# A change to a kernel

A Trainium2 kernel in Tile for eight cores. Each change is traced through the code before it is run; then its result is given, and at the end why.

## The inputs

From the reference program:

~~~python
kernel_name = 'mk_seq_postln_d1_jaxref_r4_859797'
~~~

The reference program's inputs, by name, type and shape, before any split over the cores:

~~~text
L0_attn_x: bfloat16 [2, 1024, 512]
L0_attn_Wq: bfloat16 [512, 512]
L0_attn_bq: bfloat16 [512]
L0_attn_Wk: bfloat16 [128, 512]
L0_attn_bk: bfloat16 [128]
L0_attn_Wv: bfloat16 [128, 512]
L0_attn_bv: bfloat16 [128]
L0_attn_Wo: bfloat16 [512, 512]
L0_attn_bo: bfloat16 [512]
L0_ffn_gate_w: bfloat16 [1408, 512]
L0_ffn_up_w: bfloat16 [1408, 512]
L0_ffn_down_w: bfloat16 [512, 1408]
L0_ffn_gate_s: bfloat16 [1408]
L0_ffn_up_s: bfloat16 [1408]
L0_ffn_down_s: bfloat16 [512]
~~~

## The kernel

This version passes the check below. Parts that the changes do not touch are left out, as marked.

~~~python
from collections import deque
import numpy as np
import concourse.bass as bass
import concourse.tile as tile
from concourse import mybir
from concourse.libnrt import PhysicalAddress, get_dma_mask_from_physical, logical_to_physical_core_id
F32 = mybir.dt.float32
BF = mybir.dt.bfloat16
FH = mybir.dt.float16
U32 = mybir.dt.uint32
I32 = mybir.dt.int32
AF = mybir.ActivationFunctionType
OP = mybir.AluOpType
AX = mybir.AxisListType
P = 128
D = 512
# ... lines 17 to 19 left out
QW = 0.4
def input_shard_spec():
    return {"L0_attn_x": ("core_a", None, None)}
def _tables():
    inv = 1.0 / 10000.0 ** (np.arange(0, 16, 2, dtype=np.float32) / np.float32(16))
    ang = np.arange(SEQ, dtype=np.float32)[:, None] * inv[None, :].astype(np.float32)
# ... lines 26 to 29 left out
def kernel(tc, ins, outs):
# ... lines 31 to 33 left out
    rope_d = nc.inline_tensor(_tables(), name="rope_tab")
    id_d = nc.inline_tensor(np.eye(P, dtype=np.float16), name="ident_tab")
    from contextlib import ExitStack
    with ExitStack() as es, nc.allow_low_precision(reason="bf16 and fp16 operands"), nc.allow_non_contiguous_dma(reason="broadcast rows"):
        con = es.enter_context(tc.sbuf_pool(name="con", bufs=1))
# ... lines 39 to 46 stand in the diff
        wvT = con.tile([P, 4, 128], BF, name="wvT")
        wqT = [con.tile([P, 4, 256], BF, name=f"wqT{h}") for h in range(2)]
        woT = con.tile([P, 4, D], BF, name="woT")
        gT = con.tile([P, 4, INTER], BF, name="gT")
        uT = con.tile([P, 4, INTER], BF, name="uT")
        dT = con.tile([P, NI, D], BF, name="dT")
        xT0 = [con.tile([P, 4, 256], BF, name=f"xT0{j}") for j in range(2)]
        xT1 = con.tile([P, 4, 512], BF, name="xT1")
        xoT = [con.tile([P, 4, P], BF, name=f"xoT{t}") for t in range(2)]
        xown = [con.tile([P, D], BF, name=f"xown{t}") for t in range(2)]
        xob = [con.tile([P, D], BF, name=f"xob{t}") for t in range(2)]
        csq = con.tile([P, 2, 2, 16], F32, name="csq")
        cs = con.tile([P, 8, 2, 16], F32, name="cs")
        idh = con.tile([P, P], FH, name="idh")
        idb = con.tile([P, P], BF, name="idb")
        brow = con.tile([P, 768], BF, name="brow")
        bo_b = con.tile([P, D], BF, name="bo_b")
# ... lines 64 to 68 left out
        qB = con.tile([P, 256], F32, name="qB")
        ds_b = con.tile([P, D], BF, name="ds_b")
        dsh = con.tile([P, D], BF, name="dsh")
        Kn = [con.tile([P, 4, 2, 4, 32], FH, name=f"Kn{u}") for u in range(2)]
        Vn = [con.tile([P, 4, 8, 32], BF, name=f"Vn{u}") for u in range(2)]
        Qn = [con.tile([P, 2, 4, 4, 32], FH, name=f"Qn{t}") for t in range(2)]
        Qt = [con.tile([P, 2, 4, 32], FH, name=f"Qt{t}") for t in range(2)]
        KT = [con.tile([P, 2, 256], FH, name=f"KT{u}") for u in range(4)]
        QT = [[con.tile([P, 4, P], FH, name=f"QT{t}{g}") for g in range(2)] for t in range(2)]
        SUM = con.tile([P, 2, 2, 16], F32, name="SUM")
        onat = [con.tile([P, D], BF, name=f"onat{t}") for t in range(2)]
        n2 = [con.tile([P, 32], F32, name=f"n2_{t}") for t in range(2)]
        top = [con.tile([P, 1], F32, name=f"top_{t}") for t in range(2)]
        oh = [con.tile([P, 32], F32, name=f"oh_{t}") for t in range(2)]
        noh = [con.tile([P, 32], F32, name=f"noh_{t}") for t in range(2)]
        otop = [con.tile([P, D], BF, name=f"otop{t}") for t in range(2)]
        gath = [con.tile([P, 7, D], BF, name=f"gath{t}") for t in range(2)]
        x1c = [con.tile([P, D], BF, name=f"x1c{t}") for t in range(2)]
        z20 = con.tile([P, D], F32, name="z20")
        oT1 = con.tile([P, 4, P], BF, name="oT1")
# ... lines 89 to 91 left out
        flag = con.tile([1, 1], I32, name="flag")
        res = [con.tile([P, D], BF, name=f"res{t}") for t in range(2)]
        ms = es.enter_context(tc.manual_schedule())
# ... lines 95 to 100 left out
        nc.scalar.dma_start(csq[:].rearrange("p t c d -> p (t c d)"), rope_d[:, bass.ds(blk * 2, 2), :].rearrange("p t f -> p (t f)"))
# ... lines 102 to 108 left out
        nc.gpsimd.dma_start(brow[0:1, 0:512], ins["L0_attn_bq"][:].unsqueeze(0))
        nc.gpsimd.dma_start(brow[0:1, 512:640], ins["L0_attn_bk"][:].unsqueeze(0))
        nc.gpsimd.dma_start(brow[0:1, 640:768], ins["L0_attn_bv"][:].unsqueeze(0))
        nc.sync.dma_start_transpose(gT[:], ins["L0_ffn_gate_w"][:, :])
        nc.sync.dma_start(gs_b[:], ins["L0_ffn_gate_s"][:].unsqueeze(0).to_broadcast([P, INTER]))
        nc.sync.dma_start_transpose(uT[:], ins["L0_ffn_up_w"][:, :])
        nc.sync.dma_start(us_b[:], ins["L0_ffn_up_s"][:].unsqueeze(0).to_broadcast([P, INTER]))
        nc.sync.dma_start_transpose(dT[:], ins["L0_ffn_down_w"][:, :])
        nc.sync.dma_start(ds_b[:], ins["L0_ffn_down_s"][:].unsqueeze(0).to_broadcast([P, D]))
        nc.sync.dma_start(bo_b[:], ins["L0_attn_bo"][:].unsqueeze(0).to_broadcast([P, D]))
# ... lines 119 to 125 left out
        nc.vector.memset(Kn[0][:, :, :, :, 17:18], 64.0)
        nc.vector.memset(Qn[0][:], 0.0)
        nc.gpsimd.memset(Vn[0][:], 1.0)
        nc.gpsimd.memset(mhalf[:], -0.5)
# ... lines 130 to 135 stand in the diff
            for d in rhs.shape[1:]:
                n *= d
            cols[0] += n
            nc.tensor.matmul(out, lhsT=lhsT, rhs=rhs, start=start, stop=stop, **kw)
        def tr(out, in_, ident):
            cols[0] += P
            nc.tensor.transpose(out, in_, ident)
        def kv_mm(u, ps, h, tiles=(0, 1, 2, 3)):
            w = wkT if h == 0 else wvT
            for n, i in enumerate(tiles):
                xs = xT1[:, :, i * P : (i + 1) * P] if u else xT0[i // 2][:, :, (i % 2) * P : (i % 2 + 1) * P]
                for kt in range(4):
                    mm(ps[:, n, :], xs[:, kt, :], w[:, kt, :], kt == 0, False)
                mm(ps[:, n, :], ones[:], brow[:, 512 + h * 128 : 640 + h * 128], False, True)
        def v_copy(u, ps, eng):
            eng(Vn[u][:, :, :, 0:16], ps[:].rearrange("p t (h d) -> p t h d", d=16))
        def k_rope(u, ps, i0=0, n=4, between=None):
            kin = ps.rearrange("p t (h d) -> p t h d", d=16)
# ... lines 154 to 166 stand in the diff
                    tr(pt[:, gg, i, :], Kn[u][:, i0 + i, gg].rearrange("p j d -> p (j d)"), idh[:])
        def k_copy(u, pt, eng):
            eng(KT[u][:].rearrange("p g (t k) -> p g t k", k=P), pt)
# ... lines 170 to 176 stand in the diff
            mm(ps, ones[:], brow[:, gg * 256 : (gg + 1) * 256], False, True)
        def q_rope(t, gg, src):
# ... lines 179 to 208 stand in the diff
                nc.tensor.matmul(
                    s[:, i, :],
                    lhsT=KT[c // 2][32 * j : 32 * j + 32, gg, (c % 2) * P : (c % 2 + 1) * P],
# ... lines 212 to 229 stand in the diff
                nc.tensor.matmul(
                    o[32 * j : 32 * j + 32, :],
                    lhsT=Vn[c // 4][:, c % 4, gg * 4 + j, :],
# ... lines 233 to 409 stand in the diff
                nc.scalar.activation(y[:], lv[:], AF.Exp, scale=-0.5)
                return mv, y, nm
            y = wk.tile([P, 1], F32, name="rs_y")
            v = wk.tile([P, 1], F32, name="rs_v")
            nc.gpsimd.tensor_scalar(v[:], mv[:, 1:2], 1e-5, None, OP.add)
# ... lines 415 to 449 stand in the diff
                pg = ps_m.tile([P, 4, P], F32, tag="m", name="psg")
                pu = ps_m.tile([P, 4, P], F32, tag="m", name="psu")
                for (pw, w) in ((pg, gT), (pu, uT)):
                    for i in range(n):
                        for kt in range(4):
                            mm(pw[:, i, :], w[:, kt, (i0 + i) * P : (i0 + i + 1) * P], x1T[:, kt, :], (kt == 0), (kt == 3))
                            if kt % 2 == 1:
                                yield 0
# ... lines 458 to 464 stand in the diff
                mm(pf[:], hT[:, i, :], dT[:, i, :], False, (i == NI - 1))
                yield 0
            nc.scalar.copy(z2, pf[:])
            yield 0
        def safe_rows(t):
            sm = SUM[:, t].rearrange("p g h -> p (g h)")
            ge = wk.tile([P, 32], F32, name="okge")
            nc.gpsimd.tensor_scalar(ge[:], sm, 1e-30, None, OP.is_ge)
            if t == 0:
                nc.gpsimd.tensor_tensor(ge[:], ge[:], noh[0][:], OP.mult)
            le = wk.tile([P, 32], F32, name="okle")
            nc.gpsimd.tensor_scalar(le[:], sm, 1e34, None, OP.is_le)
            nc.gpsimd.tensor_tensor(okb[:, t, :], ge[:], le[:], OP.mult)
        def gen_safe0():
            safe_rows(0)
            yield 0
        def gen_ot1():
# ... lines 482 to 488 stand in the diff
                nc.gpsimd.tensor_tensor(xob[t][:], xown[t][:], bo_b[:], OP.add)
            for kt in range(4):
                nc.gpsimd.tensor_tensor(gT[:, kt, :], gT[:, kt, :], gs_b[:], OP.mult)
            for kt in range(4):
                nc.gpsimd.tensor_tensor(uT[:, kt, :], uT[:, kt, :], us_b[:], OP.mult)
            nc.gpsimd.tensor_scalar(dsh[:], ds_b[:], 0.5, None, OP.mult)
            for i in range(NI):
                nc.gpsimd.tensor_tensor(dT[:, i, :], dT[:, i, :], dsh[:], OP.mult)
            for t in range(2):
                nc.gpsimd.memset(gath[t][:], 0.0)
        nc.vector.tensor_copy(idb[:], idh[:])
        wt = ps_s.tile([P, 2, 512], F32, tag="sa", name="pswarm")
        def dummy(n):
# ... lines 502 to 508 stand in the diff
        dummy(6)
        ptx = ps_m.tile([P, 4, P], BF, tag="m", name="psx0")
        x_tr(0, ptx[:])
        dummy(2)
        psqa = ps_o.tile([P, 512], F32, tag="o", name="psqa")
        psqb = ps_s.tile([P, 2, 512], F32, tag="sb", name="psqb")
        q_mm(0, 0, psqa[:, 0:256])
        w_tr(wkT, wkn)
        q_mm(0, 1, psqb[:, 0, 0:256])
        q_rope(0, 0, psqa[:, 0:256])
        sq0 = wk.tile([P, 2, 4, 4, 16], F32, name="sq0")
        nc.scalar.copy(qB[:], psqb[:, 0, 0:256])
        for gg, src in ((1, qB[:]), (0, psqa[:, 0:256])):
            nc.scalar.activation(sq0[:, gg].rearrange("p r j d -> p j r d"), src.rearrange("p (j r d) -> p j r d", r=4, d=16), AF.Square)
        nc.scalar.dma_start(xown[1][:], xr[bass.ds(blk * 2 + 1, 1), :, :].rearrange("a p d -> p (a d)"))
        def n2_half(gg):
            nc.vector.tensor_reduce(n2[0][:, gg * 16 : gg * 16 + 16], sq0[:, gg].rearrange("p r j d -> p (r j) d"), AX.X, OP.add)
# ... lines 526 to 530 left out
        nc.gpsimd.memset(Qt[0][:], 0.0)
        nc.gpsimd.memset(Qn[1][:], 0.0)
        nc.gpsimd.memset(Qt[1][:], 0.0)
        dummy(2)
        pka = ps_m.tile([P, 2, 128], F32, tag="m", name="psk0a")
        kv_mm(0, pka, 0, (0, 1))
        k_rope(0, pka[:], 0, 2, lambda: n2_half(0))
        pkb = ps_m.tile([P, 2, 128], F32, tag="m", name="psk0b")
# ... lines 539 to 545 stand in the diff
        ptq = ps_o.tile([P, 4, P], FH, tag="o", name="psqt0")
        q_tr(0, 0, ptq)
        q_copy(0, 0, ptq[:], nc.vector.tensor_copy)
        pv0 = ps_m.tile([P, 4, 128], F32, tag="m", name="psv0")
        kv_mm(0, pv0[:, 0:2], 1, (0, 1))
# ... lines 551 to 612 stand in the diff
            c0 = cols[0]
# ... lines 614 to 621 stand in the diff
            zh = z1[h][:, 0, 0:256]
            mm(zh, idb[:], xob[1][:, h * 256 : (h + 1) * 256], True, False)
            for kt in range(2):
                mm(zh, oT1[:, kt, :], woT[:, kt, h * 256 : (h + 1) * 256], False, False)
        pt = ps_o.tile([P, 4, 4, 32], BF, tag="o", name="psob")
        for r in range(4):
            tr(pt[:, r].rearrange("p j d -> p (j d)"), obt[:, r * P : (r + 1) * P], idb[:])
        rec = wk.tile([P, 4, 4], F32, name="recf")
        nc.vector.reciprocal(rec[:], pt[:, :, :, 16])
        nc.vector.tensor_tensor(
            onat[1][:, 256:512].rearrange("p (j r d) -> p r j d", r=4, d=16), pt[:, :, :, 0:16],
            rec[:].unsqueeze(3).to_broadcast([P, 4, 4, 16]), OP.mult)
        nc.vector.tensor_copy(SUM[:, 1, 1, :].rearrange("p (r j) -> p r j", r=4), pt[:, :, :, 16])
        safe_rows(1)
        fill(1800)
        pt = ps_o.tile([P, 2, P], BF, tag="o", name="psot1")
        for kt in range(2):
            tr(pt[:, kt, :], onat[1][:, (kt + 2) * P : (kt + 3) * P], idb[:])
        nc.scalar.copy(oT1[:, 2:4, :], pt[:])
        nc.scalar.preload_act_table_set("natural_log_exp_and_others")
        fill(600)
        for h in range(2):
            for kt in (2, 3):
                mm(z1[h][:, 0, 0:256], oT1[:, kt, :], woT[:, kt, h * 256 : (h + 1) * 256], False, kt == 3)
        def ln_halves(dst, zs, mv, y, nm):
            nmy = wk.tile([P, 1], F32, name="nmy")
            nc.scalar.activation(nmy[:], nm[:], AF.Identity, scale=y[:])
            nc.scalar.activation(dst[:, 256:512], zs[1], AF.Identity, bias=nmy[:], scale=y[:])
            ln_apply(dst[:, 0:256], zs[0], mv, y)
        zs = [z1[h][:, 0, 0:256] for h in range(2)]
        stats = ln_stats(zs, "act")
        pc = ps_o.tile([1, 64], F32, tag="o", name="pscnt")
        nc.tensor.matmul(pc[:], lhsT=warm[:, 0:1], rhs=okb[:].rearrange("p t h -> p (t h)"), start=True, stop=True)
        nc.vector.tensor_reduce(flag[:], pc[:], AX.X, OP.add)
        ln_halves(x1c[1], zs, *stats)
        nc.scalar.preload_act_table_set("silu_and_others")
        fill(3000)
        x1T = wk.tile([P, 4, P], BF, name="x1T")
        trans4(x1T[:], x1c[1])
# ... lines 661 to 667 stand in the diff
        def proj(pw, w, i0, n):
            for i in range(n):
                for kt in range(4):
                    mm(pw[:, i, :], w[:, kt, (i0 + i) * P : (i0 + i + 1) * P], x1T[:, kt, :], (kt == 0), (kt == 3))
        sgs = []
        for (i0, n), pg in zip(chunks, pgs):
            proj(pg, gT, i0, n)
            sg = wk.tile([P, 4, P], F32, name="sg", bufs=3)
            nc.scalar.activation(sg[:, 0:n], pg[:, 0:n], AF.Silu)
            sgs.append(sg)
            if i0 == 0:
                lnorm(res[0][:], z20[:])
        nc.scalar.preload_act_table_set("natural_log_exp_and_others")
        for (i0, n), pu, sg in zip(chunks, pus, sgs):
            proj(pu, uT, i0, n)
            nc.vector.scalar_tensor_tensor(hT[:, i0 : i0 + n, :], sg[:, 0:n], 2.0, pu[:, 0:n], OP.mult, OP.mult)
        pf = [ps_m.tile([P, 256], F32, tag="m", name="psf") for h in range(2)]
        for h in range(2):
            mm(pf[h][:], idb[:], x1c[1][:, h * 256 : (h + 1) * 256], True, False)
            for i in range(8):
                mm(pf[h][:], hT[:, i, :], dT[:, i, h * 256 : (h + 1) * 256], False, False)
        for h in range(2):
            for i in range(8, NI):
                mm(pf[h][:], hT[:, i, :], dT[:, i, h * 256 : (h + 1) * 256], False, i == NI - 1)
# ... lines 692 to 694 left out
        with tc.If(good < P * 63):
            for t in range(2):
                nc.vector.memset(qheads(t)[:, :, 16:18], 0.0)
                mxs = wk.tile([P, 32, 2], F32, name="mxs")
                for rnd in range(2):
                    for gg in range(2):
                        pt = ps_m.tile([P, 4, P], FH, tag="m", name="psqf")
                        q_tr(t, gg, pt)
                        q_copy(t, gg, pt[:], nc.vector.tensor_copy)
                    if rnd == 1:
                        break
                    for gg in range(2):
                        for r in range(4):
                            for j in range(4):
                                for h in range(2):
                                    ps = ps_m.tile([P, 512], F32, tag="m", name="psmx")
                                    for i in range(2):
                                        nc.tensor.matmul(
                                            ps[:, i * 256 : (i + 1) * 256],
# ... lines 714 to 718 left out
                                    nc.vector.tensor_reduce(mxs[:, k, h : h + 1], ps[:], AX.X, OP.max)
                    mneg = wk.tile([P, 32], F32, name="mneg")
                    nc.vector.tensor_tensor(mneg[:], mxs[:, :, 0], mxs[:, :, 1], OP.max)
                    nc.vector.tensor_scalar(mneg[:], mneg[:], -1.0, None, OP.mult)
                    nc.vector.tensor_scalar(qheads(t)[:, :, 17:18], mneg[:].unsqueeze(2), 1.0 / 64, None, OP.mult)
                    nc.vector.scalar_tensor_tensor(qheads(t)[:, :, 16:17], qheads(t)[:, :, 17:18], -64.0, mneg[:].unsqueeze(2), OP.mult, OP.add)
# ... lines 725 to 733 stand in the diff
                        pass
                for g in (gen_ln1(t), gen_ffn(t, z20[:])):
                    for _ in g:
                        pass
                rs = wk.tile([P, D], BF, name="rs")
                lnorm(rs[:], z20[:], "dve")
# ... lines 740 to 761 left out
~~~

## The check

Each version is built for the chip and then run in the instruction-level simulator with its race detector on. The run must end, and the outputs must be finite and agree with the reference within bounds. A version can fail by a data race, a semaphore race, a deadlock, NaN or inf, wrong values, a read of memory that it has not written, or a refusal by the build. The simulator fills memory that was never written with NaN and refuses most reads of bytes that still belong to an earlier tile. Tile gives a tile its slot at its first write; tiles of one tag take their slots in the order in which the code first writes them, while other ready work may be reordered; a deadlock over slots is found when the kernel is built. The race detector takes semaphore waits and drains, with what follows from them, as order. Queue order serves between TensorE's matmuls and transposes, except in the row-tile case below; on another engine it does not order a compute instruction's write after an earlier compute instruction's read, whatever the distance. It also counts as data races, when nothing orders them, two engines on one PSUM bank and 32-partition quadrant, reads included; two matmuls from different row tiles of one tiling mode into one bank and quadrant; and two Pool instructions in which different Q7 cores both read or both write the same 16 partitions, the cores being counted from each operand's start partition. A wait on an engine's compute instruction covers its earlier compute instructions. Most reads of SBUF or PSUM bytes last written under another tensor's name are refused, padding included.

## Change 1, to the kernel above

~~~diff
--- before.py
+++ after.py
@@ -39,8 +39,8 @@
         wk = es.enter_context(tc.sbuf_pool(name="wk", bufs=2))
         pp = es.enter_context(tc.sbuf_pool(name="pp", bufs=8))
         ps_s = es.enter_context(tc.psum_pool(name="ps_s", bufs=1))
-        ps_o = es.enter_context(tc.psum_pool(name="ps_o", bufs=1))
-        ps_m = es.enter_context(tc.psum_pool(name="ps_m", bufs=3))
+        ps_o = es.enter_context(tc.psum_pool(name="ps_o", bufs=2))
+        ps_m = es.enter_context(tc.psum_pool(name="ps_m", bufs=2))
         wkT = con.tile([P, 4, 128], BF, name="wkT")
         wkn = con.tile([P, D], BF, name="wkn")
         wvn = con.tile([P, D], BF, name="wvn")
@@ -130,6 +130,23 @@
         nc.gpsimd.memset(eps[:], 1e-5)
         junk = wk.tile([P, 1], BF, name="junk")
         nc.scalar.activation(junk[:], warm[:, 0:1], AF.Exp)
+        now = [0.0]
+        dve_end = [0.0]
+        class Dve:
+            def __getattr__(self, name):
+                op = getattr(nc.vector, name)
+                def call(*a, **k):
+                    src = a[1] if len(a) > 1 and hasattr(a[1], "dtype") else a[0]
+                    n = 1
+                    for d in src.shape[1:]:
+                        n *= d
+                    wide = src.dtype in (F32, U32, I32)
+                    dve_end[0] = max(dve_end[0], now[0] + 500) + n * (1.05 if wide else 0.55) + 130 + (64 if n > 64 else 0)
+                    return op(*a, **k)
+                return call
+        dve = Dve()
+        def after_dve(more=0):
+            return dve_end[0] + 250 + more
         cols = [0]
         def mm(out, lhsT, rhs, start, stop, **kw):
             n = 1
@@ -154,13 +171,13 @@
             ct = cs[:, 4 * u + i0 : 4 * u + i0 + n]
             t1 = wk.tile([P, 4, 8, 16], FH, name="t1")[:, 0:n]
             t2 = wk.tile([P, 4, 8, 16], FH, name="t2")[:, 0:n]
-            nc.vector.tensor_tensor(t2[:, :, :, 0:8], kin[:, :, :, 8:16], ct[:, :, 1, 0:8].unsqueeze(2).to_broadcast([P, n, 8, 8]), OP.mult)
-            nc.vector.tensor_tensor(t2[:, :, :, 8:16], kin[:, :, :, 0:8], ct[:, :, 1, 8:16].unsqueeze(2).to_broadcast([P, n, 8, 8]), OP.mult)
-            nc.vector.tensor_tensor(t1, kin, ct[:, :, 0].unsqueeze(2).to_broadcast([P, n, 8, 16]), OP.mult)
+            dve.tensor_tensor(t2[:, :, :, 0:8], kin[:, :, :, 8:16], ct[:, :, 1, 0:8].unsqueeze(2).to_broadcast([P, n, 8, 8]), OP.mult)
+            dve.tensor_tensor(t2[:, :, :, 8:16], kin[:, :, :, 0:8], ct[:, :, 1, 8:16].unsqueeze(2).to_broadcast([P, n, 8, 8]), OP.mult)
+            dve.tensor_tensor(t1, kin, ct[:, :, 0].unsqueeze(2).to_broadcast([P, n, 8, 16]), OP.mult)
             if between:
                 between()
             kout = Kn[u][:, i0 : i0 + n].rearrange("p t g j d -> p t (g j) d")[:, :, :, 0:16]
-            nc.vector.tensor_tensor(kout, t1, t2, OP.add)
+            dve.tensor_tensor(kout, t1, t2, OP.add)
         def k_tr(u, i0, pt):
             for i in range(2):
                 for gg in range(2):
@@ -170,7 +187,7 @@
         def x_tr(t, pt):
             for kt in range(4):
                 tr(pt[:, kt, :], xown[t][:, kt * P : (kt + 1) * P], idb[:])
-            nc.vector.tensor_copy(xoT[t][:], pt)
+            dve.tensor_copy(xoT[t][:], pt)
         def q_mm(t, gg, ps):
             for kt in range(4):
                 mm(ps, xoT[t][:, kt, :], wqT[gg][:, kt, :], (kt == 0), False)
@@ -179,30 +196,34 @@
             qin = src.rearrange("p (h d) -> p h d", d=16)
             t1 = wk.tile([P, 16, 16], FH, name="tq1")
             t2 = wk.tile([P, 16, 16], FH, name="tq2")
-            nc.vector.tensor_tensor(t2[:, :, 0:8], qin[:, :, 8:16], csq[:, t, 1, 0:8].unsqueeze(1).to_broadcast([P, 16, 8]), OP.mult)
-            nc.vector.tensor_tensor(t2[:, :, 8:16], qin[:, :, 0:8], csq[:, t, 1, 8:16].unsqueeze(1).to_broadcast([P, 16, 8]), OP.mult)
-            nc.vector.tensor_tensor(t1[:], qin, csq[:, t, 0].unsqueeze(1).to_broadcast([P, 16, 16]), OP.mult)
+            dve.tensor_tensor(t2[:, :, 0:8], qin[:, :, 8:16], csq[:, t, 1, 0:8].unsqueeze(1).to_broadcast([P, 16, 8]), OP.mult)
+            dve.tensor_tensor(t2[:, :, 8:16], qin[:, :, 0:8], csq[:, t, 1, 8:16].unsqueeze(1).to_broadcast([P, 16, 8]), OP.mult)
+            dve.tensor_tensor(t1[:], qin, csq[:, t, 0].unsqueeze(1).to_broadcast([P, 16, 16]), OP.mult)
             a = t1[:].rearrange("p (j r) d -> p j r d", r=4)
             b = t2[:].rearrange("p (j r) d -> p j r d", r=4)
             o = Qn[t][:, gg].rearrange("p r j d -> p j r d")[:, :, :, 0:16]
-            nc.vector.tensor_tensor(o, a, b, OP.add)
+            dve.tensor_tensor(o, a, b, OP.add)
         def qheads(t):
             return Qn[t][:].rearrange("p g r j d -> p (g r j) d")
         def q_norm(t, sq):
-            nc.vector.tensor_reduce(n2[t][:], sq[:], AX.X, OP.add)
-            nc.vector.tensor_reduce(top[t][:], n2[t][:], AX.X, OP.max)
+            dve.tensor_reduce(n2[t][:], sq[:], AX.X, OP.add)
+            dve.tensor_reduce(top[t][:], n2[t][:], AX.X, OP.max)
         def q_shift(t):
-            nc.vector.tensor_reduce(top[t][:], n2[t][:], AX.X, OP.max)
+            dve.tensor_reduce(top[t][:], n2[t][:], AX.X, OP.max)
             ohm = wk.tile([P, 32], F32, name="ohm")
-            nc.vector.tensor_scalar(ohm[:], n2[t][:], top[t][:], -30000.0, OP.is_ge, OP.mult)
-            nc.vector.scalar_tensor_tensor(qheads(t)[:, :, 16:17], n2[t][:].unsqueeze(2), -QW, ohm[:].unsqueeze(2), OP.mult, OP.add)
+            dve.tensor_scalar(ohm[:], n2[t][:], top[t][:], -30000.0, OP.is_ge, OP.mult)
+            dve.scalar_tensor_tensor(qheads(t)[:, :, 16:17], n2[t][:].unsqueeze(2), -QW, ohm[:].unsqueeze(2), OP.mult, OP.add)
         def q_tr(t, gg, pt):
             for r in range(4):
                 tr(pt[:, r, :], Qn[t][:, gg, r].rearrange("p j d -> p (j d)"), idh[:])
         def q_copy(t, gg, pt, eng):
             eng(QT[t][gg][:], pt)
+        steps = [(0, 0, c) for c in range(4)] + [(0, 1, c) for c in range(8)] + [(0, 0, c) for c in range(4, 8)]
+        steps += [(1, gg, c) for gg in range(2) for c in range(8)]
+        def unit(m):
+            return steps[m][0] * 2 + steps[m][1]
         def scores(m, h):
-            t, gg, c = m // 16, (m // 8) % 2, m % 8
+            t, gg, c = steps[m]
             s = ps_s.tile([P, 2, 512], F32, tag="sa" if h == 0 else "sb", name="pss")
             for i in range(2):
                 j = 2 * h + i
@@ -212,18 +233,20 @@
                     rhs=QT[t][gg][32 * j : 32 * j + 32].rearrange("p r q -> p (r q)"),
                     start=True, stop=True,
                 )
+            now[0] += 904
             e = pp.tile([P, 2, 512], BF, tag="e", name="e")
             nc.scalar.activation(e[:], s[:], AF.Exp, scale=0.25)
             return e
+        qdone, locked = [0], [False]
         otile = {}
         obs = {}
         ready = [False, False]
         def get_o(m):
-            if m // 8 not in otile:
-                otile[m // 8] = ps_o.tile([P, 512], F32, tag="o", name="pso")
-            return otile[m // 8]
+            if unit(m) not in otile:
+                otile[unit(m)] = ps_o.tile([P, 512], F32, tag="o", name="pso")
+            return otile[unit(m)]
         def pv(m, ea, eb):
-            gg, c = (m // 8) % 2, m % 8
+            t, gg, c = steps[m]
             o = get_o(m)
             for j in range(4):
                 e = ea if j < 2 else eb
@@ -233,177 +256,183 @@
                     rhs=e[:, j % 2, :],
                     start=(c == 0), stop=(c == 7), tile_position=(0, 32 * j), skip_group_check=True,
                 )
-        def gen_kv():
+        def gen_kvq():
+            pt = ps_m.tile([P, 4, P], BF, tag="m", name="psx1")
+            x_tr(1, pt[:])
+            yield 0
             pk1 = ps_m.tile([P, 4, 128], F32, tag="m", name="psk1")
             kv_mm(1, pk1[:, 0:2], 0, (0, 1))
             yield 0
             kv_mm(1, pk1[:, 2:4], 0, (2, 3))
             k_rope(1, pk1[:])
-            yield 0
+            kdone = after_dve()
+            yield 0
+            ps = ps_m.tile([P, D], F32, tag="m", name="psq")
+            q_mm(1, 0, ps[:, 0:256])
+            q_rope(1, 0, ps[:, 0:256])
+            yield 0
+            q_mm(1, 1, ps[:, 256:512])
+            yield min(kdone, 10500)
+            pt = ps_m.tile([P, 2, 2, 2, P], FH, tag="m", name="pskt1")
+            for i in range(2):
+                k_tr(1, 2 * i, pt[:, i])
+                k_copy(2 + i, pt[:, i], dve.tensor_copy)
+            kdone = after_dve()
+            q_rope(1, 1, ps[:, 256:512])
+            yield min(kdone, 14000)
             pv1 = ps_m.tile([P, 4, 128], F32, tag="m", name="psv1")
             kv_mm(1, pv1[:, 0:2], 1, (0, 1))
             yield 0
             kv_mm(1, pv1[:, 2:4], 1, (2, 3))
-            yield 0
-            for i in range(2):
-                pt = ps_m.tile([P, 2, 2, P], FH, tag="m", name="pskt1")
-                k_tr(1, 2 * i, pt)
-                k_copy(2 + i, pt[:], nc.vector.tensor_copy)
-            v_copy(1, pv1, nc.vector.tensor_copy)
-            q_rope(0, 1, qB[:])
+            v_copy(1, pv1, dve.tensor_copy)
             yield 0
         def gen_k0b():
             kv_mm(0, pv0[:, 2:4], 1, (2, 3))
-            v_copy(0, pv0, nc.vector.tensor_copy)
+            v_copy(0, pv0, dve.tensor_copy)
             yield 0
             ptb = ps_m.tile([P, 2, 2, P], FH, tag="m", name="pskt0b")
             k_tr(0, 2, ptb)
-            k_copy(1, ptb[:], nc.vector.tensor_copy)
+            k_copy(1, ptb[:], dve.tensor_copy)
+            q_rope(0, 1, qB[:])
+            qdone[0] = after_dve()
             yield 0
         def gen_q0b():
+            yield min(qdone[0], 5000)
             pt = ps_m.tile([P, 4, P], FH, tag="m", name="psqt")
             q_tr(0, 1, pt)
-            q_copy(0, 1, pt[:], nc.vector.tensor_copy)
+            q_copy(0, 1, pt[:], dve.tensor_copy)
             yield 0
         def gen_topscore(t, out):
-            nc.vector.tensor_scalar(oh[t][:], n2[t][:], top[t][:], None, OP.is_ge)
+            dve.tensor_scalar(oh[t][:], n2[t][:], top[t][:], None, OP.is_ge)
             q = qheads(t)[:, :, 0:16]
             qm = wk.tile([P, 2, 4, 4, 16], FH, name="qm")
-            nc.vector.tensor_tensor(qm[:].rearrange("p g r j d -> p (g r j) d"), q, oh[t][:].unsqueeze(2).to_broadcast([P, 32, 16]), OP.mult)
-            yield -2
+            dve.tensor_tensor(qm[:].rearrange("p g r j d -> p (g r j) d"), q, oh[t][:].unsqueeze(2).to_broadcast([P, 32, 16]), OP.mult)
+            yield 0
             for gg in range(2):
-                nc.vector.tensor_reduce(Qt[t][:, gg, :, 0:16], qm[:, gg].rearrange("p r j d -> p j d r"), AX.X, OP.add)
-            yield -4
+                dve.tensor_reduce(Qt[t][:, gg, :, 0:16], qm[:, gg].rearrange("p r j d -> p j d r"), AX.X, OP.add)
+            yield after_dve()
             pt = ps_m.tile([P, 2, P], FH, tag="m", name="pstop")
             for gg in range(2):
                 tr(pt[:, gg, :], Qt[t][:, gg].rearrange("p j d -> p (j d)"), idh[:])
             qtt = wk.tile([P, 2, P], FH, name="qtt")
-            nc.vector.tensor_copy(qtt[:], pt[:])
-            yield 2
+            dve.tensor_copy(qtt[:], pt[:])
+            yield after_dve()
             mx = wk.tile([P, 2], F32, name="mx")
+            locked[0] = t == 0
             for h in range(2):
                 ps = ps_m.tile([P, 512], F32, tag="m", name=f"pstops{h}")
                 out.append(ps)
                 for i in range(2):
                     for gg in range(2):
                         mm(ps[:, i * 256 : (i + 1) * 256], qtt[:, gg, :], KT[2 * h + i][:, gg, :], (gg == 0), (gg == 1))
-                nc.vector.tensor_reduce(mx[:, h : h + 1], ps[:], AX.X, OP.max)
+                dve.tensor_reduce(mx[:, h : h + 1], ps[:], AX.X, OP.max)
                 yield 0
             out.append(mx)
         def gen_q1():
-            pt = ps_m.tile([P, 4, P], BF, tag="m", name="psx1")
-            x_tr(1, pt[:])
-            yield 2
-            ps = ps_m.tile([P, D], F32, tag="m", name="psq")
-            for gg in range(2):
-                q_mm(1, gg, ps[:, gg * 256 : (gg + 1) * 256])
-                yield 0
-            for gg in range(2):
-                q_rope(1, gg, ps[:, gg * 256 : (gg + 1) * 256])
-                yield -2
             q = qheads(1)[:, :, 0:16]
             sq = wk.tile([P, 32, 16], BF, name="sq1")
-            nc.vector.tensor_tensor(sq[:], q, q, OP.mult)
+            dve.tensor_tensor(sq[:], q, q, OP.mult)
             q_norm(1, sq)
-            yield -2
+            yield 0
             out = []
             yield from gen_topscore(1, out)
             mx = out[2]
             mt = wk.tile([P, 1], F32, name="mt")
-            nc.vector.tensor_tensor(mt[:], mx[:, 0:1], mx[:, 1:2], OP.max)
+            dve.tensor_tensor(mt[:], mx[:, 0:1], mx[:, 1:2], OP.max)
             a = wk.tile([P, 32], F32, name="sa")
-            nc.vector.tensor_scalar(a[:], n2[1][:], QW, None, OP.mult)
+            dve.tensor_scalar(a[:], n2[1][:], QW, None, OP.mult)
             b = wk.tile([P, 32], F32, name="sb")
-            nc.vector.scalar_tensor_tensor(b[:], a[:], mt[:], oh[1][:], OP.subtract, OP.mult)
-            nc.vector.tensor_tensor(qheads(1)[:, :, 16:17], b[:].unsqueeze(2), a[:].unsqueeze(2), OP.subtract)
-            yield -3
+            dve.scalar_tensor_tensor(b[:], a[:], mt[:], oh[1][:], OP.subtract, OP.mult)
+            dve.tensor_tensor(qheads(1)[:, :, 16:17], b[:].unsqueeze(2), a[:].unsqueeze(2), OP.subtract)
+            yield after_dve()
             for gg in range(2):
                 pt = ps_m.tile([P, 4, P], FH, tag="m", name="psqt")
                 q_tr(1, gg, pt)
-                q_copy(1, gg, pt[:], nc.vector.tensor_copy)
+                q_copy(1, gg, pt[:], dve.tensor_copy)
                 yield 0
             ready[1] = True
         def gen_top0():
             t = 0
-            nc.vector.tensor_scalar(noh[t][:], n2[t][:], top[t][:], None, OP.is_lt)
+            dve.tensor_scalar(noh[t][:], n2[t][:], top[t][:], None, OP.is_lt)
             out = []
             yield from gen_topscore(t, out)
             mx = out[2]
             nm = wk.tile([P, 1], F32, name="nm")
-            nc.vector.tensor_scalar(nm[:], mx[:, 0:1], mx[:, 1:2], -0.25, OP.max, OP.mult)
-            yield -2
+            dve.tensor_scalar(nm[:], mx[:, 0:1], mx[:, 1:2], -0.25, OP.max, OP.mult)
+            yield 0
             et = wk.tile([P, 2, 512], BF, name="et")
             for h in range(2):
                 nc.scalar.activation(et[:, h, :], out[h][:], AF.Exp, bias=nm[:], scale=0.25)
-            yield -3
+            locked[0] = False
+            yield max(after_dve(), now[0]) + 2000
             pt = ps_m.tile([P, 8, P], BF, tag="m", name="pset")
             for c in range(8):
                 tr(pt[:, c, :], et[:, c // 4, (c % 4) * P : (c % 4 + 1) * P], idb[:])
             eT = wk.tile([P, 8, P], BF, name="eT")
-            nc.vector.tensor_copy(eT[:], pt[:])
-            yield 2
+            dve.tensor_copy(eT[:], pt[:])
+            yield after_dve()
             po = ps_m.tile([P, 8, 17], F32, tag="m", name="psot")
             for c in range(8):
                 mm(po[:], eT[:, c, :], Vn[c // 4][:, c % 4, :, 0:17], (c == 0), (c == 7))
                 if c == 3:
                     yield 0
             rt = wk.tile([P, 8], F32, name="rt")
-            nc.vector.reciprocal(rt[:], po[:, :, 16])
+            dve.reciprocal(rt[:], po[:, :, 16])
             ot = wk.tile([P, 8, 16], BF, name="ot")
-            nc.vector.tensor_tensor(ot[:], po[:, :, 0:16], rt[:].unsqueeze(2).to_broadcast([P, 8, 16]), OP.mult)
+            dve.tensor_tensor(ot[:], po[:, :, 0:16], rt[:].unsqueeze(2).to_broadcast([P, 8, 16]), OP.mult)
             for gg in range(2):
                 a = ot[:, gg * 4 : gg * 4 + 4].unsqueeze(2).to_broadcast([P, 4, 4, 16])
                 w = oh[t][:, gg * 16 : gg * 16 + 16].rearrange("p (r j) -> p j r", r=4).unsqueeze(3).to_broadcast([P, 4, 4, 16])
-                nc.vector.tensor_tensor(otop[t][:, gg * 256 : (gg + 1) * 256].rearrange("p (j r d) -> p j r d", r=4, d=16), a, w, OP.mult)
+                dve.tensor_tensor(otop[t][:, gg * 256 : (gg + 1) * 256].rearrange("p (j r d) -> p j r d", r=4, d=16), a, w, OP.mult)
             ready[0] = True
             yield 0
         def gen_fin(t, gg, apart):
             ob = obs[t * 2 + gg]
-            yield -2
+            yield after_dve()
             while apart and not ready[0]:
                 yield None
             pt = ps_m.tile([P, 4, 4, 32], BF, tag="m", name="psob")
             for r in range(4):
                 tr(pt[:, r].rearrange("p j d -> p (j d)"), ob[:, r * P : (r + 1) * P], idb[:])
-            nc.vector.tensor_copy(SUM[:, t, gg, :].rearrange("p (r j) -> p r j", r=4), pt[:, :, :, 16])
+            dve.tensor_copy(SUM[:, t, gg, :].rearrange("p (r j) -> p r j", r=4), pt[:, :, :, 16])
             rec = wk.tile([P, 16], F32, name="rec")
-            nc.vector.tensor_scalar(rec[:], SUM[:, t, gg, :], 1e-35, None, OP.max)
-            nc.vector.reciprocal(rec[:], rec[:])
+            dve.tensor_scalar(rec[:], SUM[:, t, gg, :], 1e-35, None, OP.max)
+            dve.reciprocal(rec[:], rec[:])
             if apart:
-                nc.vector.tensor_tensor(rec[:], rec[:], noh[t][:, gg * 16 : gg * 16 + 16], OP.mult)
+                dve.tensor_tensor(rec[:], rec[:], noh[t][:, gg * 16 : gg * 16 + 16], OP.mult)
             ov_ = onat[t][:, gg * 256 : (gg + 1) * 256]
-            nc.vector.tensor_tensor(
+            dve.tensor_tensor(
                 ov_.rearrange("p (j r d) -> p r j d", r=4, d=16), pt[:, :, :, 0:16],
                 rec[:].rearrange("p (r j) -> p r j", r=4).unsqueeze(3).to_broadcast([P, 4, 4, 16]), OP.mult)
             if apart:
-                nc.vector.tensor_tensor(ov_, ov_, otop[t][:, gg * 256 : (gg + 1) * 256], OP.add)
-            yield 2
+                dve.tensor_tensor(ov_, ov_, otop[t][:, gg * 256 : (gg + 1) * 256], OP.add)
+            yield after_dve()
         def rsqrt_dve(var):
             v = wk.tile([P, 1], F32, name="rs_v")
-            nc.vector.tensor_scalar(v[:], var, 1e-5, None, OP.add)
+            dve.tensor_scalar(v[:], var, 1e-5, None, OP.add)
             b = wk.tile([P, 1], U32, name="rs_b")
-            nc.vector.tensor_scalar(b[:], v[:].bitcast(U32), 1, None, OP.logical_shift_right)
+            dve.tensor_scalar(b[:], v[:].bitcast(U32), 1, None, OP.logical_shift_right)
             y = wk.tile([P, 1], F32, name="rs_y")
-            nc.vector.tensor_scalar(y[:].bitcast(I32), b[:].bitcast(I32), -1.0, float(0x5F3759DF), OP.mult, OP.add)
+            dve.tensor_scalar(y[:].bitcast(I32), b[:].bitcast(I32), -1.0, float(0x5F3759DF), OP.mult, OP.add)
             for _ in range(2):
                 a = wk.tile([P, 1], F32, name="rs_a")
-                nc.vector.tensor_scalar(a[:], y[:], y[:], v[:], OP.mult, OP.mult)
-                nc.vector.tensor_scalar(a[:], a[:], -0.5, 1.5, OP.mult, OP.add)
+                dve.tensor_scalar(a[:], y[:], y[:], v[:], OP.mult, OP.mult)
+                dve.tensor_scalar(a[:], a[:], -0.5, 1.5, OP.mult, OP.add)
                 y2 = wk.tile([P, 1], F32, name="rs_y")
-                nc.vector.tensor_scalar(y2[:], y[:], a[:], None, OP.mult)
+                dve.tensor_scalar(y2[:], y[:], a[:], None, OP.mult)
                 y = y2
             return y
         def ln_stats(zs, how="pool"):
             st = wk.tile([P, len(zs), 6], F32, name=f"st{len(zs)}")
             for i, z in enumerate(zs):
-                nc.vector.bn_stats(st[:, i, :], z)
+                dve.bn_stats(st[:, i, :], z)
             mv = wk.tile([P, 2], F32, name="mv")
-            nc.vector.bn_aggr(mv[:], st[:])
+            dve.bn_aggr(mv[:], st[:])
             if how == "dve":
                 return mv, rsqrt_dve(mv[:, 1:2])
             if how == "act":
                 nm = wk.tile([P, 1], F32, name="nm1")
-                nc.vector.tensor_scalar(nm[:], mv[:, 0:1], -1.0, None, OP.mult)
+                dve.tensor_scalar(nm[:], mv[:, 0:1], -1.0, None, OP.mult)
                 lv = wk.tile([P, 1], F32, name="rs_l")
                 nc.scalar.activation(lv[:], mv[:, 1:2], AF.Ln, bias=eps[:])
                 y = wk.tile([P, 1], F32, name="rs_y")
@@ -415,35 +444,35 @@
             nc.gpsimd.tensor_tensor(y[:], v[:], mhalf[:], OP.pow)
             return mv, y
         def ln_apply(dst, z, mv, y):
-            nc.vector.tensor_scalar(dst, z, mv[:, 0:1], y[:], OP.subtract, OP.mult)
+            dve.tensor_scalar(dst, z, mv[:, 0:1], y[:], OP.subtract, OP.mult)
         def lnorm(dst, z, how="pool"):
             ln_apply(dst, z, *ln_stats([z], how))
         def trans4(dst, src):
             pt = ps_m.tile([P, 4, P], BF, tag="m", name="pst4")
             for kt in range(4):
                 tr(pt[:, kt, :], src[:, kt * P : (kt + 1) * P], idb[:])
-            nc.vector.tensor_copy(dst, pt[:])
+            dve.tensor_copy(dst, pt[:])
         def gen_ln1(t):
             oT = wk.tile([P, 4, P], BF, name="oT")
             trans4(oT[:], onat[t])
-            yield 2
+            yield after_dve()
             ps = ps_m.tile([P, D], F32, tag="m", name="psy")
             for kt in range(4):
                 mm(ps[:], oT[:, kt, :], woT[:, kt, :], (kt == 0), (kt == 3))
             z = wk.tile([P, D], F32, name="z")
-            nc.vector.tensor_tensor(z[:], ps[:], xob[t][:], OP.add)
+            dve.tensor_tensor(z[:], ps[:], xob[t][:], OP.add)
             lnorm(x1c[t][:], z[:], "dve")
-            yield 4
+            yield after_dve()
         def silu_gate(pg, n):
             th = wk.tile([P, 4, P], F32, name="th")
             nc.scalar.activation(th[:, 0:n], pg[:, 0:n], AF.Tanh, scale=0.5)
             sg = wk.tile([P, 4, P], F32, name="sg", bufs=3)
-            nc.vector.scalar_tensor_tensor(sg[:, 0:n], th[:, 0:n], 1.0, pg[:, 0:n], OP.add, OP.mult)
+            dve.scalar_tensor_tensor(sg[:, 0:n], th[:, 0:n], 1.0, pg[:, 0:n], OP.add, OP.mult)
             return sg
         def gen_ffn(t, z2):
             x1T = wk.tile([P, 4, P], BF, name="x1T")
             trans4(x1T[:], x1c[t])
-            yield 1
+            yield after_dve()
             hT = wk.tile([P, NI, P], BF, name="hT")
             for i0 in range(0, NI, 4):
                 n = min(4, NI - i0)
@@ -458,7 +487,8 @@
                         if pw is pu and i == 0:
                             sg = silu_gate(pg, n)
                         if pw is pu and i == n - 1:
-                            nc.vector.tensor_tensor(hT[:, i0 : i0 + n, :], sg[:, 0:n], pu[:, 0:n], OP.mult)
+                            dve.tensor_tensor(hT[:, i0 : i0 + n, :], sg[:, 0:n], pu[:, 0:n], OP.mult)
+            yield after_dve()
             pf = ps_m.tile([P, D], F32, tag="m", name="psf")
             mm(pf[:], idb[:], x1c[t][:], True, False)
             for i in range(NI):
@@ -482,7 +512,7 @@
             pt = ps_m.tile([P, 2, P], BF, tag="m", name="psot1")
             for kt in range(2):
                 tr(pt[:, kt, :], onat[1][:, kt * P : (kt + 1) * P], idb[:])
-            nc.vector.tensor_copy(oT1[:, 0:2, :], pt[:])
+            dve.tensor_copy(oT1[:, 0:2, :], pt[:])
             yield 0
         def folds():
             for t in range(2):
@@ -502,7 +532,7 @@
             for _ in range(n):
                 nc.tensor.matmul(wt[:, 1, :], lhsT=zero[:], rhs=warm[:], start=True, stop=True)
         def w_tr(dst, w):
-            pt = ps_m.tile([P, 4, P], BF, tag="m", name="pswt")
+            pt = ps_o.tile([P, 4, P], BF, tag="o", name="pswt")
             for kt in range(4):
                 tr(pt[:, kt, :], w[:, kt * P : (kt + 1) * P], idb[:])
             nc.scalar.copy(dst[:], pt[:])
@@ -539,7 +569,7 @@
         kv_mm(0, pkb, 0, (2, 3))
         q_shift(0)
         w_tr(wvT, wvn)
-        pta = ps_m.tile([P, 2, 2, P], FH, tag="m", name="pskt0a")
+        pta = ps_s.tile([P, 2, 2, P], FH, tag="sb", name="pskt0a")
         k_tr(0, 0, pta)
         k_copy(0, pta[:], nc.scalar.copy)
         dummy(1)
@@ -551,62 +581,66 @@
         k_rope(0, pkb[:], 2, 2)
         folds()
         lanes = []
-        def slot():
+        def slot(m):
             for l in list(lanes):
-                if l[1] == 0:
-                    n = next(l[0], "end")
-                    if n == "end":
-                        lanes.remove(l)
-                        continue
-                    if n is None:
-                        continue
-                    l[1] = n if n >= 0 else -1 - n
+                if l[1] > now[0] or (locked[0] and l is not main):
+                    continue
+                n = next(l[0], "end")
+                if n == "end":
+                    lanes.remove(l)
+                    continue
+                if n is not None:
+                    l[1] = n
                     return True
             return False
-        def window(m, want=700, least=768):
-            for l in lanes:
-                if l[1] > 0:
-                    l[1] -= 1
+        credit = [0]
+        def window(m, h):
+            credit[0] = min(credit[0] + (800 if m < 8 else 600), 800)
             c0 = cols[0]
-            while cols[0] - c0 < want and slot():
-                pass
-            short = least - (cols[0] - c0)
-            if short > 0 and (m % 8 or m == 0):
+            while credit[0] > 0 and slot(m):
+                credit[0] -= cols[0] - c0
+                used[0] += cols[0] - c0
+                c0 = cols[0]
+            if h == 0:
+                return
+            short = 768 - used[0]
+            used[0] = 0
+            if short > 0 and (steps[m][2] or m == 0):
                 o = get_o(m)
-                first = not started.get(m // 8)
+                first = not started.get(unit(m))
                 while short > 0:
                     n = min(512, max(short, 128))
                     nc.tensor.matmul(o[:, 0:n], lhsT=zero[:], rhs=warm[:, 0:n], start=first, stop=first, skip_group_check=True)
                     short -= n
+        used = [0]
         def chain(*gs):
             for g in gs:
                 yield from g
         started = {}
-        lanes.append([chain(gen_k0b(), gen_kv(), gen_q0b(), gen_q1()), 0])
-        lanes.append([gen_top0(), 7])
+        dve_end[0] = 1300
+        main = [chain(gen_k0b(), gen_q0b(), gen_kvq(), gen_q1(), gen_top0()), 0]
+        lanes.append(main)
         es_ = {}
         es_[0] = (scores(0, 0), scores(0, 1))
         for m in range(32):
-            if m % 2 == 1 or m < 4:
-                window(m)
+            window(m, 0)
             if m + 1 < 32:
                 na = scores(m + 1, 0)
-            window(m)
+            window(m, 1)
             if m + 1 < 32:
                 es_[m + 1] = (na, scores(m + 1, 1))
             if m % 2 == 1:
                 for mm_ in (m - 1, m):
                     pv(mm_, *es_.pop(mm_))
-                started[m // 8] = True
-            if m % 8 == 7 and m < 31:
-                t, gg = m // 16, (m // 8) % 2
-                ob = wk.tile([P, 512], BF, name="ob")
-                nc.vector.tensor_copy(ob[:], otile[m // 8][:])
-                obs[m // 8] = ob
-                if m == 7:
-                    lanes.append([gen_fin(0, 0, True), 0])
-                elif m == 15:
-                    lanes.append([chain(gen_fin(0, 1, True), gen_safe0(), gen_ln1(0), gen_ffn(0, z20[:])), 0])
+                started[unit(m)] = True
+            if steps[m][2] == 7 and m < 31:
+                ob = wk.tile([P, 512], BF, name="ob", bufs=3)
+                dve.tensor_copy(ob[:], otile[unit(m)][:])
+                obs[unit(m)] = ob
+                if unit(m) == 1:
+                    lanes.append([gen_fin(0, 1, True), 0])
+                elif unit(m) == 0:
+                    lanes.append([chain(gen_fin(0, 0, True), gen_safe0(), gen_ln1(0), gen_ffn(0, z20[:])), 0])
                 else:
                     lanes.insert(0, [chain(gen_fin(1, 0, False), gen_ot1()), 0])
         def fill(n):
@@ -614,8 +648,8 @@
             while lanes and cols[0] - c0 < n:
                 for l in lanes:
                     l[1] = 0
-                slot()
-        obt = wk.tile([P, 512], BF, name="ob")
+                slot(32)
+        obt = wk.tile([P, 512], BF, name="obt")
         nc.scalar.copy(obt[:], otile[3][:])
         z1 = [ps_s.tile([P, 2, 512], F32, tag=tg, name="psz") for tg in ("sa", "sb")]
         for h in range(2):
@@ -661,7 +695,7 @@
         fill(1 << 30)
         hT = wk.tile([P, NI, P], BF, name="hT")
         chunks = [(0, 4), (4, 4), (8, 3)]
-        pgs = [ps_m.tile([P, 4, P], F32, tag="m", name="psg") for _ in chunks]
+        pgs = [po_.tile([P, 4, P], F32, tag=tg, name="psg") for po_, tg in ((ps_m, "m"), (ps_m, "m"), (ps_o, "o"))]
         pus = [ps_s.tile([P, 2, 512], F32, tag="sa", name="psu"), ps_s.tile([P, 2, 512], F32, tag="sb", name="psu"), ps_o.tile([P, 512], F32, tag="o", name="psu")]
         pus = [pus[0][:, 0, :], pus[1][:, 0, :], pus[2][:]]
         pus = [a.rearrange("p (i q) -> p i q", q=P) for a in pus]
@@ -725,9 +759,9 @@
                 for gg in range(2):
                     otile.pop(t * 2 + gg)
                     for c in range(8):
-                        m = t * 16 + gg * 8 + c
+                        m = steps.index((t, gg, c))
                         pv(m, scores(m, 0), scores(m, 1))
-                    ob = wk.tile([P, 512], BF, name="ob")
+                    ob = wk.tile([P, 512], BF, name="ob", bufs=3)
                     nc.vector.tensor_copy(ob[:], otile[t * 2 + gg][:])
                     obs[t * 2 + gg] = ob
                     for _ in gen_fin(t, gg, False):
~~~

### Trace

1. The diff, in order.
 - Pools: `ps_o` goes from 1 to 2 bufs, `ps_m` from 3 to 2.
 - `Dve`: a wrapper forwards to `nc.vector` and keeps a Python time estimate in `dve_end`; `now` grows by 904 per `scores` call.
 - `steps`: unit 0 runs chunks 0-3, unit 1 chunks 0-7, unit 0 chunks 4-7, then tile 1. `unit(m)` keys `otile`, `obs` and `started`.
 - Generators: `gen_kvq` merges K, V and Q of tile 1; yields now carry times; `gen_top0` joins the main chain, with `locked`.
 - `w_tr` moves to tag "o", `pta` to tag "sb".
 - `slot`/`window`: time gates and a `credit` replace slot counts.
 - `ob` gets 3 bufs, `obt` its own tag, and the third final `psg` moves to "o". The fallback uses `steps.index`.

2. PSUM space. "sa" and "sb" hold [P,2,512] F32, 2 banks each, making 4; `ps_o` 2, `ps_m` 2. The total is 8 banks, which is all of PSUM. The new `pskt1` [P,2,2,2,P] FH is 2048 bytes, exactly one bank. SBUF grows by 1 KiB for `ob` and 2 KiB for `obt`. Left-out lines prevent a full sum, but the growth is small.

3. Wrapper. `return op(*a, **k)` emits the same instruction on the same engine. The estimate steers Python trace order and, through `used`, how many filler matmuls a window adds. Is a name used before its assignment? `used` and `main` are set before the first `window` call, so no.

4. Startup slots. "o": `psqa`, `pswt` for wk, `pswt` for wv, `psqt0`. `psqa` is last read by the `Square`, before the wv transpose; the first `pswt` is read by `nc.scalar.copy`. Two slots suffice. "sb": `psqb` is read into `qB` before `pta`, and `pta` is copied before `scores(0,1)`. "m": `ptx`, `pka`, `pkb`, `pv0`; `ptx` is copied in `x_tr` before `pkb`, and `pka` is consumed by `k_rope` before `pv0`. No wait depends on a later instruction.

5. Does any score read an unwritten QT or KT? Trace order decides, so the scheduler is run by hand. `window(m,0)` sees now = 1808(m+1), `window(m,1)` 904 more.
 - m=0: `pv0` second half (1280 columns, credit -480), then `ptb` fills KT[1]; `qdone` is about 5392. `scores(2)` is traced in m=1, after KT[1].
 - m=1: `yield min(qdone[0], 5000)` parks the lane at 5000.
 - m=2, now 5424: `q_tr(0,1)` writes QT[0][1]; `x_tr(1)` follows, then half of `psk1`. `scores(4)`, its first reader, comes in m=3.
 - m=3: rest of `psk1` and `k_rope`. m=4: `psq` first half. m=5: second half, then at 11752 `pskt1` writes KT[2] and KT[3]. Their first use is `scores(8)`, in m=7.
 - m=6 and m=7: `pv1`, then `v_copy`. Vn[1] is first read by `pv(8)` at the end of m=9.
 These all close.

6. QT[1]. At m=8 `gen_q1` starts and parks at about 19446. m=10: `pstop`. m=11: both `pstops`. m=12: the shift, parking at 25780. m=13, now 26216: both `q_tr(1, gg)` calls run with credit 800 and then 288. `scores(16)` is traced in m=15. Two iterations remain in hand.

7. O banks. Unit 0 opens at m=1 through the filler matmul, unit 1 at m=5; two slots hold both. Unit 1 is copied after m=11 and unit 0 after m=15, so units 2 (m=17) and 3 (m=25) find released slots. Does unit 0 lose its partial sum while unit 1 starts? The Trainium skill's PSUM page says a start clears the bits of its own bank and quadrants; unit 1 lies in another bank. Fillers after `started` use start=False and add zero. `pv` pairs never straddle units, since the boundaries 4, 12, 16 and 24 are even.

8. `gen_top0` with two "m" slots. It holds both `pstops` until the `et` activations. Can another lane hold one meanwhile? Other lanes then are the two `gen_fin(0, ..., True)`, waiting at `while apart and not ready[0]` without a tile, and `locked` keeps them off. `pstop` has been copied to `qtt` earlier. m=16 and m=17 trace the two scores, m=18 the exponentials, m=20 `pset`, m=21 `psot` and `ready[0]`. No third tile is demanded.

9. `gen_ffn` holds `pg` while the first two steps of `pu` are traced; `silu_gate` comes only after the second yield. Another lane's `psob` placed at that point would wait for `pg`, and its DVE copy would stand ahead of the gate's DVE operation in the queue: a possible cycle. Does it occur?
 - m=21 second window: `gen_fin(0,1)`; m=22: `gen_fin(0,0)`, parked at about 44160.
 - m=23, 44296: `gen_safe0`, then `gen_ln1` transpose, parked at 45522. Unit 2 is copied and `gen_fin(1,0)` inserted, which parks at 46682.
 - m=24, 46104: `psy`; its DVE run ends near 50115, parked at 50365, credit -1248.
 - m=26, 48816: `gen_fin(1,0)` places `psob`, parked at 51133.
 - m=27, 50624: `gen_ffn` transpose, parked at 51850. At 51528 `gen_ot1` places `psot1` and its lane ends.
 - m=28, 52432: the first `psg`. No other lane exists by then, so this interleaving is absent.

10. The tail also uses "m": `trans4(x1T[:], x1c[1])` follows `fill(3000)`. Is the FFN inside the two-step danger zone there? Each step is 256 columns. The windows from m=28 give 4, 2, 2, 3, 2, 2, 3, 2 steps, 20 in all. `fill(1800)` adds 8, `fill(600)` 3, `fill(3000)` 12, making 43. The chunks span steps 1-16, 17-32 and 33-44; in the last, `pg` is 33-38 and `pu` 39-44. The danger is after 39 or 40. After 43 the gate is already traced, only `pu` is live, and `pst4` takes the other slot. Is the count fragile? The start at m=28 has room: 51850 against 51528 and 52432, and 50365 against 50624. An earlier close gate, 44160 against 44296, also holds. Tiles placed between the fills use "o".

11. Final tiles. `fill(1 << 30)` drains the lane through `psf`. Then two `psg` take "m", the third takes "o" and the third `psu` the other "o" slot; `pscnt` has been reduced already. Both `psf` follow the Silu reads in trace order.

12. Bank sharing inside one tile. In `pskt1` the second transposes write the bank that the DVE copy of the first half reads, and `q_mm(1, 1)` writes `psq` while `q_rope` reads its first half. These are accesses to one tensor in one bank, which Tile serializes; neither makes a later instruction a precondition. The cleared bits do no harm because the first half of `psq` is complete.

13. SBUF reuse. `ob` has three slots for units 1, 0 and 2, each read by its `gen_fin`; `obt` no longer competes. `noh` is written at the start of `gen_top0`, and `ready[0]` guards its readers. The fallback pops `otile` by `t * 2 + gg`, equal to `unit`, and `steps.index` returns the matching chunk.

14. Weighing. No arithmetic changed, every first read follows its write, and the slot orders are acyclic. The riskiest access is `pst4` with two "m" slots, closed by the count of 43 in step 10. What remains is an error in that count, which would give a deadlock. The forecast is a pass.

Verdict before the run: it passes the check (chance of passing: 83 in 100).

### Result

The version passed the check.

## Why change 1 passed

A near version read memory that it had not written, or went out of bounds:

~~~text
concourse.bass_interp.WorkerFailure: Worker process crashed during simulation: 1 (exit code 1), 2 (exit code 1), 3 (exit code 1), 4 (exit code 1), 5 (exit code 1), 6 (exit code 1), 7 (exit code 1), 8 (exit code 1)
Worker 1 raised RuntimeError: Attempt to read data for sbuf tensor KT2_155 (id: 49) accessed memory that's uninitialized
(The other workers' errors are in this exception's `raised`, and on stderr.)
~~~

From that version to this one (the hunks that bear on the fault; 18 others are left out):

~~~diff
--- before.py
+++ after.py
@@ -219,6 +219,10 @@
         def q_copy(t, gg, pt, eng):
             eng(QT[t][gg][:], pt)
+        steps = [(0, 0, c) for c in range(4)] + [(0, 1, c) for c in range(8)] + [(0, 0, c) for c in range(4, 8)]
+        steps += [(1, gg, c) for gg in range(2) for c in range(8)]
+        def unit(m):
+            return steps[m][0] * 2 + steps[m][1]
         def scores(m, h):
-            t, gg, c = m // 16, (m // 8) % 2, m % 8
+            t, gg, c = steps[m]
             s = ps_s.tile([P, 2, 512], F32, tag="sa" if h == 0 else "sb", name="pss")
             for i in range(2):
@@ -259,15 +266,23 @@
             kv_mm(1, pk1[:, 2:4], 0, (2, 3))
             k_rope(1, pk1[:])
-            done = after_dve()
-            yield 0
+            kdone = after_dve()
+            yield 0
+            ps = ps_m.tile([P, D], F32, tag="m", name="psq")
+            q_mm(1, 0, ps[:, 0:256])
+            q_rope(1, 0, ps[:, 0:256])
+            yield 0
+            q_mm(1, 1, ps[:, 256:512])
+            yield min(kdone, 10500)
+            pt = ps_m.tile([P, 2, 2, 2, P], FH, tag="m", name="pskt1")
+            for i in range(2):
+                k_tr(1, 2 * i, pt[:, i])
+                k_copy(2 + i, pt[:, i], dve.tensor_copy)
+            kdone = after_dve()
+            q_rope(1, 1, ps[:, 256:512])
+            yield min(kdone, 14000)
             pv1 = ps_m.tile([P, 4, 128], F32, tag="m", name="psv1")
             kv_mm(1, pv1[:, 0:2], 1, (0, 1))
             yield 0
             kv_mm(1, pv1[:, 2:4], 1, (2, 3))
-            yield done
-            for i in range(2):
-                pt = ps_m.tile([P, 2, 2, P], FH, tag="m", name="pskt1")
-                k_tr(1, 2 * i, pt)
-                k_copy(2 + i, pt[:], dve.tensor_copy)
             v_copy(1, pv1, dve.tensor_copy)
             yield 0
~~~

The easiest place to break was the first read of `KT[2]`. The attention loop is traced while lanes place the work that writes its operands, so a `scores` call that reads `KT[2]` or `KT[3]` and is traced before `k_copy(2 + i, ...)` reads unwritten memory.

In the near version `t, gg, c = m // 16, (m // 8) % 2, m % 8` makes `scores(4, 0)`, traced in m=3, the first reader of `KT[2]`. Its generator places `pk1` and `pv1`, then waits at `yield done`. If its left-out lines are those of change 1, with this generator placed directly after `gen_k0b`, the printed estimate (not run) puts that gate at about 7525. The window before `scores(4, 0)` stands at 7232, the next at 8136, so the copy is traced too late. That fits "sbuf tensor KT2_155 ... uninitialized".

Here `steps` puts (0, 1, 0) to (0, 1, 3) at m=4 to 7, which need only `KT[0]` and `KT[1]`. Chunk 4 comes first at m=8, traced in m=7. `gen_kvq` gates its transposes with `yield min(kdone, 10500)`; `kdone` is about 10115, and they are placed in m=5 at 11752, before that read. The cap does not bind, so the reordering does most of the work.

The rule, from the check's text and the message, is that most reads of unwritten bytes are refused, this one of a matmul's `lhsT` included.

On a chip. No chip run of this version is shown, and a pass in the simulator leaves that open.

The trace in hindsight. The forecast was right. Step 5 decided it: `pskt1` at 11752 in m=5, first used by `scores(8)` in m=7. Recounting the credits and gates gives the trace's 5392, 19446, 25780, 44160 and 50365, and step 10's 20 + 8 + 3 + 12 = 43 of 44 steps.

Step 9's 51133 recounts as about 51132, which moves no window.

Step 2 could not form the SBUF total because lines are left out; the pass settles that it fits. It also settles step 14's doubt about a deadlock over the two "m" slots, and step 9's possible cycle on this schedule. The trace checked the `KT` gate without naming it the riskiest access; it ranked `pst4` first, yet the near version failed at `KT[2]`.

To carry over. When a change gates generated work by an estimated time, run the windows by hand and compare, for each operand, the iteration that traces its write with the iteration that traces its first reader. Do the same again when the order of the readers is changed.
